# A change to a kernel

A Trainium2 kernel in raw Bass. Each change is traced through the code before it is run; then its result is given, and at the end why.

## The inputs

From the reference program:

~~~python
kernel_name = 'mk_early_fusion_embed_d1_tok_img1024_r4_f2f66d'
~~~

The reference program's inputs, by name, type and shape:

~~~text
x: float32 [32, 3, 96, 96]
x_txt: int32 [32, 77]
L0_tok_ln1_g: float32 [768]
L0_tok_ln1_b: float32 [768]
L0_tok_W_proj: float32 [768, 256]
L0_tok_b_proj: float32 [256]
L0_tok_ln2_g: float32 [256]
L0_tok_ln2_b: float32 [256]
L0_tok_cls_token: float32 [1, 1, 256]
L0_tok_pos_emb: float32 [1, 37, 256]
L0_txt_coeff_weight: float32 [50257, 4]
L0_txt_base_embed_weight: float32 [4, 256]
L0_txt_lang_bias: float32 [4, 256]
L0_attn_wq: float32 [256, 256]
L0_attn_wk: float32 [256, 256]
L0_attn_wv: float32 [256, 256]
L0_attn_wo: float32 [256, 256]
L0_ffn_gw1: float32 [64, 256]
L0_ffn_gb1: float32 [64]
L0_ffn_gw2: float32 [8, 64]
L0_ffn_gb2: float32 [8]
L0_ffn_qWm: float32 [256, 256]
L0_ffn_qU: float32 [8, 256, 16]
L0_ffn_qS: float32 [8, 16]
L0_ffn_qV: float32 [8, 16, 256]
L0_ffn_qb: float32 [256]
L0_ffn_kWm: float32 [256, 256]
L0_ffn_kU: float32 [8, 256, 16]
L0_ffn_kS: float32 [8, 16]
L0_ffn_kV: float32 [8, 16, 256]
L0_ffn_kb: float32 [256]
L0_ffn_vWm: float32 [256, 256]
L0_ffn_vU: float32 [8, 256, 16]
L0_ffn_vS: float32 [8, 16]
L0_ffn_vV: float32 [8, 16, 256]
L0_ffn_vb: float32 [256]
L0_ffn_oWm: float32 [256, 256]
L0_ffn_oU: float32 [8, 256, 16]
L0_ffn_oS: float32 [8, 16]
L0_ffn_oV: float32 [8, 16, 256]
L0_ffn_ob: float32 [256]
~~~

## The kernel

This version passes the check below. Parts that the changes do not touch are left out, as marked.

~~~python
from contextlib import ExitStack
import concourse.bass as bass
from concourse import mybir
F32 = mybir.dt.float32
F32R = mybir.dt.float32r
I32 = mybir.dt.int32
U32 = mybir.dt.uint32
ALU = mybir.AluOpType
ACT = mybir.ActivationFunctionType
AX = mybir.AxisListType
B = 32
D = 256
KC = D // 128
# ... lines 14 to 18 left out
PD = CH * PATCH * PATCH
PCH = PD // 128
TXT = 77
IMG = NP + 1
T = TXT + IMG
G = 4
GT = G * T
NG = B // G
# ... lines 27 to 31 left out
NC = NB + 1
# ... lines 33 to 35 left out
E, R, GH = 8, 16, 64
ER = E * R
# ... lines 38 to 40 left out
Q_SCALE = HD ** -0.5
PROJ = ("q", "k", "v", "o")
ROW_TILE = 32
ROW_TILES = 128 // ROW_TILE
# ... lines 45 to 51 stand in the diff
        self.sem, self.per_group, self.unit, self.first = sem, per_group, unit, first
    def wait(self, eng, g, n):
        done = self.per_group * (g - self.first) + n + 1
        if done > 0:
            eng.wait_ge(self.sem, self.unit * done)
# ... lines 57 to 61 left out
    def wait(self, eng, g, n):
        self.of(g).wait(eng, g, n)
def is_mixture(g):
    return g >= NG
def sample(g, s):
    return G * (g % NG) + s
def span(g):
    return slice(G * (g % NG), G * (g % NG) + G)
def blocks_of(g):
    return (0, 1) if g == 0 else (g + 1,)
# ... lines 72 to 78 stand in the diff
        ("WARM", 6),
        ("XT", 0), ("QK", 0, 0), ("QK", 0, 1), ("QK", 0, 2), ("QK", 0, 3), ("V", 0, 0), ("S", 0, 0), ("V", 0, 1),
        ("XT", 1),
        ("AV", 0, 0), ("S", 0, 1), ("QK", 1, 0), ("TN", 0, 0), ("QK", 1, 1), ("TC", 0, 0), ("EP", 3),
        ("AV", 0, 1), ("S", 0, 2), ("QK", 1, 2), ("TN", 0, 1), ("ET", 2), ("OUT", 0, 0), ("QK", 1, 3), ("EX", 2, 0),
# ... lines 84 to 137 left out
MIXTURE_ORDER = dict(
# ... lines 139 to 154 left out
    dve=(
        ("SX", 0, 1), ("OV", -1), ("TN", 0, 0), ("OUT", -1, 3), ("M", 0, 2), ("QK", 1, 0), ("OM", -1, 0), ("TC", 0, 0),
        ("QK", 1, 1), ("MX", 0, 2), ("XT", 2),
        ("SX", 0, 2), ("TN", 0, 1), ("OUT", 0, 0), ("M", 0, 3), ("QK", 1, 2), ("OM", -1, 1), ("TC", 0, 1), ("QK", 1, 3),
        ("MX", 0, 3),
        ("SX", 0, 3), ("G", 2, 1), ("TN", 0, 2), ("OUT", 0, 1), ("M", 1, 0), ("OM", -1, 2), ("TC", 0, 2),
        ("MX", 1, 0), ("LN", 3),
        ("SX", 1, 0), ("G", 2, 2), ("XV", 2, 0), ("TN", 0, 3), ("OUT", 0, 2), ("M", 1, 1), ("OM", -1, 3),
# ... lines 163 to 169 stand in the diff
    pe=(
        ("AV", 0, 0), ("S", 0, 1), ("OV", -1), ("QK", 1, 0), ("TN", 0, 0), ("M", 0, 2), ("OM", -1, 0), ("TC", 0, 0),
        ("QK", 1, 1), ("MT", 0, 2),
        ("AV", 0, 1), ("S", 0, 2), ("QK", 1, 2), ("TN", 0, 1), ("M", 0, 3), ("OM", -1, 1), ("TC", 0, 1), ("QK", 1, 3),
        ("MT", 0, 3),
# ... lines 175 to 217 left out
LAST = 2 * NG - 1
# ... lines 219 to 246 left out
def network(nc, A, k, out):
    with ExitStack() as c:
        def sb(name, shape, dt=F32):
            return c.enter_context(nc.sbuf_tensor(name, shape, dt))
        def psum(name, shape):
            return c.enter_context(nc.psum_tensor(name, shape, F32))
        def sem(name):
            return c.enter_context(nc.semaphore(name))
        def event(name, per_group=1, unit=1, first=0):
# ... lines 256 to 262 stand in the diff
        mask = sb("mask", [T, T])
        nhalf = sb("nhalf", [128, G])
        iota = sb("iota", [G, E], I32)
        iotaf = sb("iotaf", [G, E])
        h1 = sb("h1", [GH + 1, G])
        gw1T = sb("gw1T", [128, KC, GH])
        gw2T = sb("gw2T", [GH + 1, E])
        gb1 = sb("gb1", [GH, 1])
        cols = sb("cols", [128, NCOLS])
# ... lines 272 to 281 stand in the diff
        pve = sb("pve", [128, BLOCKS])
        prs = sb("prs", [128, BLOCKS])
        ystat = sb("ystat", [128, BLOCKS, 6])
        ymv = sb("ymv", [128, BLOCKS, 2])
# ... lines 286 to 294 left out
        with ExitStack() as first:
            coefT = [first.enter_context(nc.sbuf_tensor(f"coefT{p}", [3 * NC, GATHERS * 128], F32R)) for p in range(2)]
# ... lines 297 to 303 left out
        def col(name, n=None):
            first, count = COLS[name]
            return cols[:, first:first + count] if n is None else cols[:, first + n:first + n + 1]
# ... lines 307 to 315 left out
        xnT = [sb(f"xnT{p}", [128, KC, GT], F32R) for p in range(2)]
        xnT_low = [sb(f"xnT_low{p}", [128, KC, GT], F32R) for p in range(2)]
# ... lines 318 to 326 left out
        xvs = [sb(f"xvs{n}", [128, GT]) for n in range(3)]
# ... lines 328 to 332 left out
        with ExitStack() as first:
            def early(name, shape, dt=F32):
                return first.enter_context(nc.sbuf_tensor(name, shape, dt))
# ... lines 336 to 349 left out
        topi = sb("topi", [G, 8], U32)
# ... lines 351 to 354 left out
        gval = sb("gval", [G, 2])
# ... lines 356 to 367 left out
        w_upper, w_lower = sem("w_upper"), sem("w_lower")
        last_out_filled, last_res_ready = (Event(sem(n), G, first=LAST) for n in ("last_out_filled", "last_res_ready"))
        o_upper, o_lower, rows_clear = sem("o_upper"), sem("o_lower"), sem("rows_clear")
        lin_lower = sem("lin_lower")
        xt_filled, xnT_ready, low_ready = event("xt_filled", KC), event("xnT_ready", KC), event("low_ready", KC)
# ... lines 373 to 375 left out
        v_filled, v_ready = event("v_filled", 2), event("v_ready", 2)
# ... lines 377 to 380 left out
        tc_filled, ctxT_ready = event("tc_filled", G), event("ctxT_ready", G)
        out_filled, res_ready = event("out_filled", G), event("res_ready", G)
        def mixture_event(name, per_group=1, unit=1):
            return event(name, per_group, unit, NG)
# ... lines 385 to 391 stand in the diff
        ov_filled, xvo_high_ready = mixture_event("ov_filled"), mixture_event("xvo_high_ready")
        xvo_ready = mixture_event("xvo_ready", G)
        ctx_high_ready, ctx_low_ready = mixture_event("ctx_high_ready", KC * G), mixture_event("ctx_low_ready", KC * G)
        m_filled, max_done = mixture_event("m_filled", 2 * G), mixture_event("max_done", 2 * G)
# ... lines 396 to 401 stand in the diff
        base_loaded, cls_loaded, idx_loaded = sem("base_loaded"), sem("cls_loaded"), sem("idx_loaded")
        gathered = [sem(f"gathered{p}") for p in range(2)]
        consts, ident_ready = sem("consts"), sem("ident_ready")
        two_ready, wg_ready, wsum_filled, wsum_ready = sem("two_ready"), sem("wg_ready"), sem("wsum_filled"), sem("wsum_ready")
# ... lines 406 to 416 left out
        def ring(*use):
            return psA[turns[use]]
# ... lines 419 to 432 left out
        def run(engine, part, after=None):
            last = None
            for i, name, g, args in steps_of(engine):
                if after is not None and last is not None and i != last and last in after:
                    after[last]()
                last = i
                part[name](g, *args)
        with nc.Block() as block:
            @block.tensor
            def _(pe):
# ... lines 443 to 451 left out
                def split_products(w, w_at, x, x_at, weights_stay):
                    wh, wl = upper[w][w_at], lower[w][w_at]
                    xh, xl = xnT[x][x_at], xnT_low[x][x_at]
                    pairs = ((wh, xl), (wl, xh), (wh, xh))
                    return list(pairs) if weights_stay else [(b, a) for a, b in pairs]
                def accumulate(ps, *products, first=True, last=True):
                    for n, (lhsT, rhs) in enumerate(products):
                        mm = nc.tensor.matmul(ps, lhsT, rhs, start=first and n == 0,
                                              stop=last and n == len(products) - 1)
                    return mm
                def XT(g):
                    for kc in range(KC):
# ... lines 464 to 466 left out
                        for s in range(G):
                            mm = nc.tensor.transpose(ps[:, s * T:(s + 1) * T],
                                                     xn[:, s, kc * 128:(kc + 1) * 128], ident[0:T, 0:T])
                        mm.then_inc(xt_filled.sem, 1)
                def QK(g, n):
                    mix = is_mixture(g)
                    ps = next_a(("QK", g, n, 0), full_ready if mix else qk_relu, g, n)
                    tensor, cc = divmod(n, KC)
                    name = "qk"[tensor]
                    if n == 0:
# ... lines 477 to 482 stand in the diff
                    for kc in range(KC):
                        products += split_products(w, (slice(None), kc, cols), g % 2, (slice(None), kc), True)
# ... lines 485 to 491 stand in the diff
                    ps = next_a(("V", g, n, 0), v_ready, g, n)
                    w = "mT_v" if mix else "lw_v"
                    if mix:
                        xvs_ready.wait(pe, g, 2)
                    for i in range(2):
                        cols = slice((2 * n + i) * T, (2 * n + i + 1) * T)
                        products = []
# ... lines 499 to 505 stand in the diff
                    cols = slice(s * T, (s + 1) * T)
                    for cc in range(KC):
                        for r in range(ROW_TILES):
                            rows = slice(r * ROW_TILE, (r + 1) * ROW_TILE)
                            mm = nc.tensor.matmul(
# ... lines 511 to 513 left out
                            if cc == KC - 1 and r % 2 == 1:
                                mm.then_inc(filled.sem, 1)
                def S(g, s):
# ... lines 517 to 522 left out
                    if mix:
                        mwide_ready.wait(pe, g, s)
                        for r in range(ROW_TILES):
                            rows = slice(r * ROW_TILE, (r + 1) * ROW_TILE)
# ... lines 527 to 530 left out
                def M(g, s):
# ... lines 532 to 536 left out
                def MT(g, s):
# ... lines 538 to 541 left out
                def G_(g, n):
# ... lines 543 to 546 left out
                                   ).then_inc(h1_filled.sem, 1)
                    elif n == 1:
                        ps = next_a(("G", g, n, 0), top_ready, g, 1)
                        h1_ready.wait(pe, g, 0)
                        nc.tensor.matmul(ps[0:G, 0:E], h1[:], gw2T[:], start=True, stop=True
# ... lines 552 to 573 stand in the diff
                        v_ready.wait(pe, g, s // 2)
                    for p in range(2):
                        probs_ready.wait(pe, g, 2 * s + p)
                        for cc in range(KC):
                            for r in (2 * p, 2 * p + 1):
                                for par in range(2):
                                    h = cc * HALF_HEADS + 2 * r + par
                                    mm = nc.tensor.matmul(
# ... lines 582 to 584 left out
                    mm.then_inc(av_filled.sem, 1)
                def TN(g, s):
                    fill("N", ctx_ready, g, s)
                    avT_ready.wait(pe, g, s)
                    for n in range(4):
                        mm = nc.tensor.transpose(psN[0:T, n * 128:(n + 1) * 128], avT[:, n], ident[:])
                    mm.then_inc(tn_filled.sem, 1)
                def TC(g, s):
# ... lines 593 to 596 left out
                    for kc in range(KC):
                        mm = nc.tensor.transpose(
# ... lines 599 to 601 left out
                    mm.then_inc(tc_filled.sem, 1)
# ... lines 603 to 605 left out
                def OV(g):
# ... lines 607 to 610 left out
                    products = []
# ... lines 612 to 614 left out
                    accumulate(ps[:, 0:GT], *products).then_inc(ov_filled.sem, 1)
# ... lines 616 to 622 left out
                def OS(g, s):
                    ps = next_a(("OS", g, s, 0), xvo_ready, g, s)
                    cols = slice(s * T, (s + 1) * T)
                    ctx_low_ready.wait(pe, g, KC * s + KC - 1)
                    products = []
# ... lines 628 to 630 left out
                    accumulate(ps[:, 0:T], *products).then_inc(ov_filled.sem, 1)
                def OM(g, s):
# ... lines 633 to 636 left out
                    cols = slice(s * T, (s + 1) * T)
                    products = []
# ... lines 639 to 642 left out
                    products = split_operands("uT_o", slice(None), xvo_high[:, cols], xvo_low[:, cols])
                    accumulate(out_bank(g, s)[0:T, 0:D], *products, first=False).then_inc(produced(g).sem, 1)
                def EP(blk):
# ... lines 646 to 650 left out
                    if blk == 0:
                        pe.wait_ge(wg_ready, PCH)
# ... lines 653 to 667 left out
                def ET(g):
                    q = g // 2
                    for n, (first, last) in enumerate(TURNS):
                        ps = next_a(("ET", g, n), coefT_ready, q, n)
                        cp_ready.wait(pe, q, 1)
                        for m in range(first, last):
                            mm = nc.tensor.transpose(ps[0:3 * NC, (m - first) * 128:(m - first + 1) * 128],
                                                     cparts[q % 2][:, m].rearrange("p a n -> p (a n)"), ident[:])
                        mm.then_inc(et_filled.sem, 1)
                def EX(g, n):
# ... lines 678 to 681 left out
                    for i in range(2):
                        first = (G * (g % 2) + 2 * n + i) * TXT
                        mm = nc.tensor.matmul(ps[0:TXT, i * D:(i + 1) * D], coefT[g // 2 % 2][:, first:first + TXT],
                                              bases[:], start=True, stop=True)
                    mm.then_inc(ex_filled.sem, 1)
# ... lines 687 to 689 left out
                accumulate(psO[0:2, 0:D], *((two[:, kc], wraw[:, kc]) for kc in range(PCH))).then_inc(wsum_filled, 1)
# ... lines 691 to 693 left out
            def _(act):
# ... lines 695 to 699 left out
                def QK(g, n):
                    ps = ring("QK", g, n, 0)
                    tensor, cc = divmod(n, KC)
# ... lines 703 to 708 left out
                    else:
                        full_ready.wait(act, g, n - 2)
                        nc.scalar.activation(expo[n % 2][:], ps[:, 0:GT], ACT.Exp)
                        nc.scalar.activation(relu[n % 2][:], ps[:, 0:GT], ACT.Relu).then_inc(qk_relu.sem, 1)
                def V(g, n):
                    v_filled.wait(act, g, n)
# ... lines 715 to 724 left out
                def G_(g, n):
# ... lines 726 to 729 left out
                    else:
                        gate.wait(act, g, 1)
# ... lines 732 to 736 left out
                def TC(g, s):
# ... lines 738 to 742 left out
                    for kc in range(KC):
                        nc.scalar.activation(ctx_high[:, kc, s * T:(s + 1) * T], psN[:, kc * T:(kc + 1) * T], ACT.Identity,
                                             bias=col("bias_v", kc)).then_inc(ctx_high_ready.sem, 1)
# ... lines 746 to 760 left out
                def EX(g, n):
                    ex_filled.wait(act, g, n)
                    at = hid[0:TXT, sample(g, 2 * n):sample(g, 2 * n) + 2]
                    nc.scalar.activation(at.rearrange("p b e -> p (b e)"), ring("EX", g, n, 0)[0:TXT], ACT.Copy
                                         ).then_inc(text_ready.sem, 1)
                def split(layer, names):
                    for n in names:
                        nc.scalar.activation(upper[layer + n][:], plain[layer + n][:], ACT.Copy).then_inc(w_upper, 1)
                def SPLIT(_):
                    act.wait_ge(lin_loaded, 16 * 3)
                    split("lw_", "qkv")
                def split_mT():
                    act.wait_ge(mix_loaded, 16 * MIXES)
                    split("mT_", "qkv")
                def store_last_image():
                    b = sample(LAST, G - 1)
# ... lines 777 to 784 stand in the diff
                        nc.scalar.activation(upper[n][:], plain[n][:], ACT.Copy).then_inc(o_upper, 1)
                act.wait_ge(cols_loaded, 16)
                for n, name in enumerate(("g1", "b1")):
                    nc.scalar.activation(two[:, :, n], col(name), ACT.Copy).then_inc(two_ready, 1)
                nc.scalar.mul(bias_qs[:], col("bias_q"), Q_SCALE).then_inc(init_act, 1)
                act.wait_ge(w_loaded, 16 * 2)
                for kc in range(1, PCH, 2):
                    nc.scalar.activation(wg[:, kc], wraw[:, kc], ACT.Copy, scale=col("g1", kc)).then_inc(wg_ready, 1)
                act.wait_ge(wsum_filled, 1)
                nc.scalar.activation(gb_rows[:], psO[0:2, 0:D], ACT.Copy).then_inc(wsum_ready, 1)
                act.wait_ge(wsum_filled, 3)
# ... lines 796 to 802 stand in the diff
                def LN(g):
                    if not is_mixture(g):
                        for blk in blocks_of(g):
                            dve.wait_ge(z_landed[blk % 2], 16 * (blk // 2 + 1))
# ... lines 807 to 809 left out
                    for s in range(G):
                        nc.vector.bn_stats(stat[:, s], hid[:, sample(g, s)]).then_inc(ln_stats.sem, 1)
# ... lines 812 to 816 left out
                    nc.vector.tensor_scalar(ve[:], mv[:, :, 1], LN_EPS, None, ALU.add).then_inc(ln_var.sem, 1)
                    nc.vector.tensor_scalar(mneg[:], mv[:, :, 0], -1.0, None, ALU.mult).then_inc(ln_var.sem, 1)
                def QK(g, n):
                    if not is_mixture(g):
                        tensor, cc = divmod(n, KC)
                        qk_relu.wait(dve, g, n)
                        nc.vector.scalar_tensor_tensor(full[tensor][g % 2][:, cc], expo[n % 2][:], 1.0, relu[n % 2][:],
                                                       ALU.min, ALU.add).then_inc(full_ready.of(g).sem, 1)
# ... lines 825 to 832 left out
                def M(g, s):
# ... lines 834 to 843 left out
                def MX(g, s):
# ... lines 845 to 849 left out
                def XT(g):
                    for kc in range(KC):
                        ps = ring("XT", g, kc)
                        xnT_ready.wait(dve, g, kc)
                        nc.vector.tensor_tensor(xnT_low[g % 2][:, kc], ps[:, 0:GT], xnT[g % 2][:, kc].bitcast(F32),
                                                ALU.subtract).then_inc(low_ready.sem, 1)
                        if is_mixture(g):
                            nc.vector.tensor_reduce(pooled[:, kc], ps[:, 0:GT].rearrange("p (s t) -> p s t", s=G),
                                                    AX.X, ALU.add).then_inc(pool_ready.sem, 1)
                def G_(g, n):
                    ps = ring("G", g, n, 0)
                    if n == 1:
# ... lines 862 to 881 stand in the diff
                    ps = psN[0:T].rearrange("p (h w) -> p h w", w=VW)
                    sums = ps[:, :, HD]
                    if not is_mixture(g):
                        nc.vector.tensor_scalar(den[:], sums, DEN_EPS, None, ALU.add).then_inc(den_ready.sem, 1)
# ... lines 886 to 889 left out
                    nc.vector.tensor_tensor(ctxt[:], ps[:, :, 0:HD], rden[:].unsqueeze(2).broadcast_to([T, HEADS, HD]),
                                            ALU.mult).then_inc(ctx_ready.sem, 1)
                def TC(g, s):
                    if is_mixture(g):
                        cols = slice(s * T, (s + 1) * T)
                        ctx_high_ready.wait(dve, g, KC * s + KC - 1)
                        for kc in range(KC):
                            nc.vector.scalar_tensor_tensor(
                                ctx_low[:, kc, cols], psN[:, kc * T:(kc + 1) * T], col("bias_v", kc),
                                ctx_high[:, kc, cols].bitcast(F32), ALU.add, ALU.subtract).then_inc(ctx_low_ready.sem, 1)
                def OV(g):
# ... lines 901 to 908 left out
                    for s in range(G):
                        cols, b = slice(s * T, (s + 1) * T), sample(g, s)
                        nc.vector.scalar_tensor_tensor(
                            xvo_low[:, cols], ps[:, cols], cT[:, 3, b:b + 1], xvo_high[:, cols].bitcast(F32),
                            ALU.mult, ALU.subtract).then_inc(xvo_ready.sem, 1)
                def OUT(g, s):
                    add_output(g, s, psO)
                def add_output(g, s, bank):
                    hb = hid[:, sample(g, s)]
                    produced(g).wait(dve, g, s)
                    nc.vector.tensor_tensor(hb, bank[0:T, 0:D], hb, ALU.add).then_inc(summed(g).sem, 1)
                def OM(g, s):
# ... lines 921 to 923 left out
                def OS(g, s):
                    ps = ring("OS", g, s, 0)
                    cols, b = slice(s * T, (s + 1) * T), sample(g, s)
# ... lines 927 to 930 left out
                    nc.vector.scalar_tensor_tensor(
                        xvo_low[:, cols], ps[:, 0:T], cT[:, 3, b:b + 1], xvo_high[:, cols].bitcast(F32),
                        ALU.mult, ALU.subtract).then_inc(xvo_ready.sem, 1)
                def clear_rows():
                    for rows in mrow_later:
                        nc.vector.memset(rows[:], 0.0).then_inc(rows_clear, 1)
                    dve.wait_ge(rows_clear, 2)
                def TS(g, n):
                    q = g // 2
                    at = gath[:, q]
                    wide = [128, GATHERS, NB]
                    if n == 0:
                        dve.wait_ge(gathered[q % 2], 16 * GATHERS * (q // 2 + 1))
                        nc.vector.tensor_reduce(cmax[:], at, AX.X, ALU.max).then_inc(ts.sem, 1)
# ... lines 945 to 949 left out
                    nc.vector.tensor_reduce(csum[:], at, AX.X, ALU.add).then_inc(ts.sem, 1)
# ... lines 951 to 999 left out
                def EZ(blk):
                    zb = z[blk % 2]
                    nc.vector.scalar_tensor_tensor(zb[:], zb[:], ymv[:, blk, 0:1], row("g2"), ALU.subtract,
                                                   ALU.mult).then_inc(zn_ready.sem, 1)
# ... lines 1004 to 1009 left out
                def BASES(_):
                    dve.wait_ge(prep, 2)
                    nc.vector.tensor_scalar(bscale[:], bscale[:], float(D) ** 0.5, 0.1, ALU.mult, ALU.max).then_inc(prep, 1)
                    nc.vector.tensor_scalar(blow[:], blow[:], -1.0, None, ALU.mult).then_inc(prep, 1)
                    dve.wait_ge(base_loaded, 16)
                    nc.vector.tensor_tensor(b15[:], braw[:, 0], braw[:, 1], ALU.add).then_inc(prep, 1)
                    dve.wait_ge(prep, 5)
                    nc.vector.tensor_scalar(b15[:], b15[:], bscale[:, 0:1], None, ALU.mult).then_inc(prep, 1)
                    dve.wait_ge(cls_loaded, 32)
                    nc.vector.tensor_tensor(cls[:, 0], cls[:, 0], cls[:, 1], ALU.add).then_inc(cls_ready, 1)
# ... lines 1020 to 1024 left out
                def BIAS(_):
                    dve.wait_ge(rows_loaded, 16)
                    dve.wait_ge(wsum_filled, 3)
                    nc.vector.tensor_tensor(ybias[:], psO[:, 0:D], row("bproj"), ALU.add).then_inc(wsum_ready, 1)
                def QM(g, cc):
                    full_ready.wait(dve, g, cc)
# ... lines 1031 to 1034 left out
                def LNX(g):
                    ln_rstd.wait(dve, g, 1)
                    for s in range(G // 2, G):
                        nc.vector.tensor_scalar(xn[:, s], hid[:, sample(g, s)], rstd[:, s:s + 1], shiftn[:, s:s + 1],
                                                ALU.mult, ALU.add).then_inc(xn_ready.sem, 1)
# ... lines 1040 to 1057 left out
                nc.vector.tensor_reduce(
                    minus_slot[:], ident[:].rearrange("p (r w) -> p w r", r=ROW_TILES)[:, 0:2 * SLOTS].rearrange(
                        "p (c w) r -> p w r c", c=2), AX.XY, ALU.add).then_inc(init_dve, 1)
# ... lines 1061 to 1063 left out
                nc.vector.tensor_reduce(blow[:], ident[0:3 * NC, 2 * NC:3 * NC], AX.X, ALU.add).then_inc(prep, 1)
# ... lines 1065 to 1067 left out
                nc.vector.tensor_scalar(minus_slot[:], minus_slot[:], -1.0, None, ALU.mult).then_inc(init_dve, 1)
# ... lines 1069 to 1071 left out
                for kc in range(0, PCH, 2):
                    nc.vector.tensor_scalar(wg[:, kc], wraw[:, kc], col("g1", kc), None, ALU.mult).then_inc(wg_ready, 1)
# ... lines 1074 to 1077 left out
            def _(pool):
                def LN(g):
# ... lines 1080 to 1083 left out
                    nc.gpsimd.tensor_tensor(shiftn[:], mneg[:], rstd[:], ALU.mult).then_inc(ln_rstd.sem, 1)
                def halves(g, tensor, cc, ready):
                    full_ready.wait(pool, g, KC * tensor + cc)
# ... lines 1087 to 1090 left out
                def QM(g, cc):
                    halves(g, 0, cc, qhalf_ready)
                def KM(g, cc):
                    halves(g, 1, cc, khalf_ready)
                def G_(g, n):
                    def chained(e, ins):
                        ins.then_inc(gate.sem, 1)
                        gate.wait(pool, g, e)
                    top_ready.wait(pool, g, 1)
# ... lines 1100 to 1102 left out
                    chained(2, nc.gpsimd.tensor_scalar(gden[:], gexp[:], 1.0, None, ALU.add))
                    chained(3, nc.gpsimd.tensor_tensor(gval[:, 0:1], gden[:], minus1[:], ALU.pow))
                    chained(4, nc.gpsimd.tensor_tensor(gval[:, 1:2], gexp[:], gval[:, 0:1], ALU.mult))
                    for i in range(2):
                        chained(5 + i, nc.gpsimd.tensor_scalar(
# ... lines 1108 to 1113 stand in the diff
                    nc.gpsimd.tensor_tensor(hg, hg, row("ob")[0:T].unsqueeze(1).broadcast_to([T, G, D]), ALU.add
                                            ).then_inc(hob_ready.sem, 1)
                def GA(g):
                    q = g // 2
                    if q == 0:
                        pool.wait_ge(idx_loaded, 16)
                    for n in range(GATHERS):
                        nc.gpsimd.indirect_dma_start(
                            gath[:, q, n], None, A["coeff"],
                            bass.IndirectOffsetOnAxis(ap=idx[:, q, n:n + 1], axis=0)).then_inc(gathered[q % 2], 16)
                def EW(blk):
# ... lines 1125 to 1130 left out
                    nc.gpsimd.tensor_tensor(pos, pos, row("b2"), ALU.add).then_inc(pos_ready.sem, 1)
                def EV(blk):
# ... lines 1133 to 1135 left out
                def weight_rest(n, name):
                    pool.wait_ge(w_upper, n + 1)
                    nc.gpsimd.tensor_tensor(lower[name][:], plain[name][:], upper[name][:].bitcast(F32), ALU.subtract
                                            ).then_inc(w_lower, 1)
                def MASK(_):
# ... lines 1141 to 1150 left out
                def later_constants():
                    nc.gpsimd.memset(h1[:], 1.0).then_inc(init_pool, 1)
                    nc.gpsimd.memset(minus1[:], -1.0).then_inc(init_pool, 1)
                    nc.gpsimd.iota(iota[:], pattern=[[1, E]], base=0, channel_multiplier=0).then_inc(init_pool, 1)
# ... lines 1155 to 1163 stand in the diff
                        nc.gpsimd.tensor_tensor(lower[name][:], plain[name][:], upper[name][:].bitcast(F32), ALU.subtract
                                                ).then_inc(o_lower, 1)
                def rests_mT():
                    for n, w in enumerate("qkv"):
                        weight_rest(3 + n, "mT_" + w)
                pool.dma_start(idx[:], A["idx"]).then_inc(idx_loaded, 16)
                nc.gpsimd.memset(ident[:], 0.0).then_inc(consts, 1)
                pool.wait_ge(consts, 1)
                nc.gpsimd.affine_select(out=ident[:], in_=ident[:], compare_op=ALU.not_equal, fill=1.0, base=0,
# ... lines 1173 to 1180 stand in the diff
                    sp.dma_start(xin[blk % RING][:], A["xin"][blk]).then_inc(x_loaded[blk % RING], 16)
                def place_block(blk):
                    z_ready.wait(sp, blk, 0)
                    first = TXT + 1
                    to = hid[first + MAIN:T] if blk == 0 else hid[first:first + MAIN, span(blk - 1)]
                    sp.dma_start(to.rearrange("t b e -> t (b e)"), z[blk % 2][:]).then_inc(z_landed[blk % 2], 16)
                def store(rows, bs):
                    to = out[bs, IMG:T] if rows.start < TXT else out[bs, rows.start - TXT:rows.stop - TXT]
                    sp.dma_start(to.rearrange("b t d -> t b d"), hid[rows, bs]).then_inc(stored, 16)
                sp.dma_start(cols[:], A["cols"]).then_inc(cols_loaded, 16)
                for n in range(2):
                    part = slice(n * PCH // 2, (n + 1) * PCH // 2)
                    sp.dma_start(wraw[:, part], A["w_proj"][:, part]).then_inc(w_loaded, 16)
                load_block(0)
                for n in range(2):
                    sp.dma_start(cls[:, n], A["cls"][n].partition_broadcast(B)).then_inc(cls_loaded, 16)
                sp.dma_start(braw[:], A["bases"]).then_inc(base_loaded, 16)
                sp.dma_start(rows[:], A["rows"].partition_broadcast(128)).then_inc(rows_loaded, 16)
                load_block(1)
                load_block(2)
                for n in "qkv":
                    sp.dma_start(plain["lw_" + n][:], A["lw_" + n]).then_inc(lin_loaded, 16)
                sp.wait_ge(cls_ready, 1)
                sp.dma_start(hid[TXT:TXT + 1], cls[:, 0]).then_inc(cls_landed, 16)
                place_block(0)
                place_block(1)
                for p in range(2):
                    sp.wait_ge(z_landed[p], 16)
                load_block(3)
                place_block(2)
                load_block(4)
                sp.dma_start(plain["lw_o"][:], A["lw_o"]).then_inc(wo_loaded, 16)
# ... lines 1213 to 1223 stand in the diff
                assert (mixes, rests) == (MIXES, RESTS)
                load_block(6)
                for blk in range(4, BLOCKS):
                    place_block(blk)
                    if blk + RING < BLOCKS:
# ... lines 1229 to 1235 stand in the diff
                        n_stores += 1
                for s in range(G):
                    summed(LAST).wait(sp, LAST, s)
                    b = sample(LAST, s)
                    for part in parts[:1] if s == G - 1 else parts:
                        store(part, slice(b, b + 1))
                        n_stores += 1
                n_stores += 2
# ... lines 1244 to 1250 stand in the diff
            with nc.sbuf_tensor(name, shape, F32) as first:
                pass
            return first, place(f"{name}_lower", shape, F32R)
        k["hid"] = place("hid", [T, B, D])
        k["ident"] = place("ident", [128, 128])
        k["plain"]["lw_o"] = place("lw_o", [128, KC, D])
# ... lines 1257 to 1268 stand in the diff
            if n == "q":
                k["upper"]["mT_o"] = place("mT_o_upper", [128, KC, D], F32R)
            elif n == "k":
                k["upper"]["vT_o"] = place("vT_o_upper", [128, KC, ER], F32R)
                k["upper"]["uT_o"] = place("uT_o_upper", [ER, D], F32R)
            else:
                k["xvo_high"] = place("xvo_high", [128, KC * D], F32R)
        with nc.sbuf_tensor("wraw", [128, PCH, D], F32) as k["wraw"]:
            pass
        for n in "qkv":
# ... lines 1279 to 1289 stand in the diff
    import concourse.bacc as bacc
    from concourse.bass_utils import run_bass_kernel_spmd
    nc = bacc.Bacc("TRN2", target_bir_lowering=False, num_devices=1)
    given = {name.removeprefix("L0_"): np.asarray(value) for name, value in inputs.items()}
    laid = {}
    def chunks(a):
        return a.reshape(-1, 128, a.shape[-1]).transpose(1, 0, 2)
# ... lines 1297 to 1311 left out
    table = np.stack([np.concatenate([given["txt_base_embed_weight"], lang[2:3]]),
                      np.concatenate([lang, np.zeros_like(lang[2:3])])], axis=1)
    laid["bases"] = np.concatenate([table] * 3)
    tokens = np.pad(given["x_txt"].reshape(NG // 2, PAIR), ((0, 0), (0, GATHERS * 128 - PAIR)))
    laid["idx"] = tokens.reshape(NG // 2, GATHERS, 128).transpose(2, 0, 1)
    laid["coeff"] = given["txt_coeff_weight"]
# ... lines 1318 to 1325 stand in the diff
    arrays, aps = {}, {}
    for name, value in laid.items():
        a = np.ascontiguousarray(value)
        arrays[f"in_{name}"] = a
# ... lines 1330 to 1333 left out
~~~

## The check

Each version is built for the chip and then run in the instruction-level simulator with its race detector on. The run must end, and the outputs must be finite and agree with the reference within bounds. A version can fail by a data race, a semaphore race, a deadlock, NaN or inf, wrong values, a read of memory that it has not written, or a refusal by the build. The simulator fills memory that was never written with NaN and refuses most reads of bytes that still belong to an earlier tile.

## Change 1, to the kernel above

~~~diff
--- before.py
+++ after.py
@@ -45,7 +45,9 @@
 SLOTS = 2 * KC
 COLS = dict(g1=(0, PCH), b1=(PCH, PCH), bias_q=(12, KC), bias_k=(14, KC), bias_v=(16, KC), svals=(18, 4))
 NCOLS = 22
-MIXES, RESTS = 8, 7
+MIXES, RESTS = 5, 4
+SEL = G * 2 * R
+VSEL, USEL = 3 * KC * R, 3 * D + 3
 ROWS = ("bproj", "g2", "b2", "ob")
 class Event:
     def __init__(self, sem, per_group=1, unit=1, first=0):
@@ -72,7 +74,7 @@
 PAIRED = ("GA", "TS", "TE", "ET")
 BY_BLOCK = ("EP", "ES", "EA", "EZ", "EW", "EV")
 LINEAR_ONLY = ("ET", "EX", "TS", "TE", "GA", "OUT")
-MIXTURE_ONLY = ("HB", "G", "XV", "M", "MT", "MX", "KM", "OV", "OM")
+MIXTURE_ONLY = ("HB", "XP", "G", "XV", "M", "MT", "MX", "KM", "OV", "OM")
 FIRST_ORDER = dict(
     pe=(
         ("EP", 0), ("PICK", 0), ("EP", 1), ("EP", 2), ("ET", 0), ("EX", 0, 0), ("EX", 0, 1), ("EX", 1, 0), ("EX", 1, 1),
@@ -163,7 +165,7 @@
         ("TC", 0, 3), ("XV", 2, 1), ("XV", 2, 2), ("MX", 1, 1),
     ),
     pool=(
-        ("QM", 1, 0), ("QM", 1, 1), ("KM", 1, 0), ("KM", 1, 1), ("G", 2, 1), ("LN", 3), ("HB", 1),
+        ("QM", 1, 0), ("QM", 1, 1), ("XP", 2), ("KM", 1, 0), ("KM", 1, 1), ("G", 2, 1), ("LN", 3), ("HB", 1),
     ),
 )
 BEFORE_LAST_ORDER = dict(
@@ -256,7 +258,7 @@
             return Event(sem(name), per_group, unit, first)
         def layer_event(name, per_group):
             return LayerEvent(sem(f"{name}_lin"), sem(f"{name}_mix"), per_group)
-        hid, ident, upper, lower, plain, u_w = (k[n] for n in ("hid", "ident", "upper", "lower", "plain", "uT"))
+        hid, ident, upper, lower, plain, v_sel = (k[n] for n in ("hid", "ident", "upper", "lower", "plain", "v_sel"))
         wraw, wg, xvo_high, xvo_low, gwide, cT = (
             k[n] for n in ("wraw", "wg", "xvo_high", "xvo_low", "gwide", "cT"))
         v_ext = [sb(f"v_ext{p}", [T, G, HEADS, VW]) for p in range(2)]
@@ -272,10 +274,14 @@
         rows = sb("rows", [128, len(ROWS), D])
         bias_qs = sb("bias_qs", [128, KC])
         two = sb("two", [128, PCH, 2])
-        wsum = sb("wsum", [128, D])
-        ybias = sb("ybias", [128, D])
-        yt = sb("yt", [128, D])
-        z = [sb(f"z{n}", [128, D]) for n in range(2)]
+        with ExitStack() as first:
+            wsum, ybias, yt, *z = (first.enter_context(nc.sbuf_tensor(name, [128, D], F32))
+                                   for name in ("wsum", "ybias", "yt", "z0", "z1"))
+        x_plain = sb("x_plain", [128, KC, GT])
+        w_sel = sb("w_sel", [128, 3, G])
+        gown = sb("gown", [G, G, 2, R])
+        sb("z_rest", [128, 5 * D - KC * GT - 3 * G - SEL])
+        u_sel = [sb(f"u_sel{p}", [SEL, USEL]) for p in range(2)]
         pstat = sb("pstat", [128, BLOCKS, 2, 6])
         pmv = sb("pmv", [128, BLOCKS, 2])
         pneg = sb("pneg", [128, BLOCKS])
@@ -385,7 +391,7 @@
         khalf_ready = mixture_event("khalf_ready", KC)
         pool_ready, h1_filled = mixture_event("pool_ready", KC), mixture_event("h1_filled")
         h1_ready, lg_filled = mixture_event("h1_ready"), mixture_event("lg_filled")
-        top_ready, gate = mixture_event("top_ready", 2), mixture_event("gate", 9)
+        top_ready, gate = mixture_event("top_ready", 2), mixture_event("gate", 10)
         gexp_ready = mixture_event("gexp_ready")
         gt_filled, cT_ready = mixture_event("gt_filled"), mixture_event("cT_ready", 4)
         xv_filled, xvs_ready = mixture_event("xv_filled", 3), mixture_event("xvs_ready", 3)
@@ -396,6 +402,8 @@
         mt_filled, mwide_ready = mixture_event("mt_filled", G), mixture_event("mwide_ready", G)
         hob_ready, stored = mixture_event("hob_ready"), sem("stored")
         mpart = mixture_event("mpart", 2 * G)
+        v_selected, u_selected = mixture_event("v_selected", 2 * G, 16), mixture_event("u_selected", 2 * G, 16)
+        x_ready = mixture_event("x_ready")
         w_loaded, cols_loaded, rows_loaded = sem("w_loaded"), sem("cols_loaded"), sem("rows_loaded")
         x_loaded, wo_loaded = [sem(f"x_loaded{n}") for n in range(RING)], sem("wo_loaded")
         lin_loaded, mix_loaded, rest_loaded = sem("lin_loaded"), sem("mix_loaded"), sem("rest_loaded")
@@ -477,6 +485,8 @@
                         low_ready.wait(pe, g, KC - 1)
                         if g == 0:
                             pe.wait_ge(lin_lower, 3)
+                        if g == NG:
+                            pe.wait_ge(w_lower, 3)
                     cols = slice(cc * 128, (cc + 1) * 128)
                     w = ("mT_" if mix else "lw_") + name
                     products = []
@@ -485,7 +495,7 @@
                     if mix:
                         if cc == 0:
                             xvs_ready.wait(pe, g, tensor)
-                        products.append((u_w[name][:, cols], xvs[tensor][:]))
+                        products.append((u_sel[g % 2][:, tensor * D + cc * 128:tensor * D + (cc + 1) * 128], xvs[tensor][:]))
                     accumulate(ps[:, 0:GT], *products).then_inc(qk_filled.sem, 1)
                 def V(g, n):
                     mix = is_mixture(g)
@@ -499,7 +509,7 @@
                         for kc in range(KC):
                             products += split_products(w, (slice(None), kc), g % 2, (slice(None), kc, cols), False)
                         if mix:
-                            products.append((xvs[2][:, cols], u_w["v"][:]))
+                            products.append((xvs[2][:, cols], u_sel[g % 2][:, 2 * D:3 * D]))
                         mm = accumulate(ps[0:T, i * D:(i + 1) * D], *products)
                     mm.then_inc(v_filled.sem, 1)
                 def heads(g, s, stays, moves, filled, first):
@@ -552,22 +562,22 @@
                                          ).then_inc(lg_filled.sem, 1)
                     else:
                         ps = next_a(("G", g, n, 0), cT_ready, g, 3)
-                        gate.wait(pe, g, 8)
-                        nc.tensor.transpose(ps[:, 0:G], gwide[:].rearrange("p e r -> p (e r)"), ident[0:G, 0:G]
+                        gate.wait(pe, g, 9)
+                        nc.tensor.transpose(ps[:, 0:G], gwide[:].rearrange("p e r -> p (e r)"), ident[0:G, 0:G])
+                        nc.tensor.transpose(ps[:, G:2 * G], gown[:].rearrange("p s k r -> p (s k r)"), ident[0:G, 0:G]
                                             ).then_inc(gt_filled.sem, 1)
                 def XV(g, n):
                     ps = next_a(("XV", g, n, 0), xvs_ready, g, n)
-                    if g == NG and n == 0:
-                        pe.wait_ge(w_lower, 6)
-                        pe.wait_ge(mix_loaded, 16 * MIXES)
-                        pe.wait_ge(rest_loaded, 16 * RESTS)
                     if n == 0:
-                        low_ready.wait(pe, g, KC - 1)
-                    products = []
+                        x_ready.wait(pe, g, 0)
+                        v_selected.wait(pe, g, 2 * G - 1)
                     for kc in range(KC):
-                        at = (slice(None), kc)
-                        products += split_products("vT_" + PROJ[n], at, g % 2, at, True)
-                    accumulate(ps[:, 0:GT], *products).then_inc(xv_filled.sem, 1)
+                        for s in range(G):
+                            at = (n * KC + kc) * R
+                            mm = nc.tensor.matmul(ps[2 * R * s:2 * R * (s + 1), 0:T],
+                                                  v_sel[:, 2 * s:2 * s + 2, at:at + R], x_plain[:, kc, s * T:(s + 1) * T],
+                                                  start=kc == 0, stop=kc == KC - 1, skip_group_check=True)
+                    mm.then_inc(xv_filled.sem, 1)
                 def AV(g, s):
                     fill("O", avT_ready, g, s)
                     if s % 2 == 0:
@@ -777,8 +787,7 @@
                     last_res_ready.wait(act, LAST, G - 1)
                     for first, last in ((0, IMG - 1), (IMG - 1, IMG)):
                         act.dma_start(out[b, first:last], hid[TXT + first:TXT + last, b]).then_inc(stored, 16)
-                def split_vT():
-                    split("vT_", "qkv")
+                def rest_landed():
                     act.wait_ge(rest_loaded, 16 * RESTS)
                 def split_o():
                     for n in ("mT_o", "vT_o", "uT_o"):
@@ -796,7 +805,7 @@
                 nc.scalar.activation(wsum[:], psN[:, 0:D], ACT.Copy).then_inc(wsum_ready, 1)
                 act.wait_ge(init_act, 1)
                 run("act", dict(XT=XT, QK=QK, V=V, SX=SX, G=G_, AV=AV, TC=TC, LNX=LNX, TE=TE, ET=ET, EX=EX,
-                                SPLIT=SPLIT), {2: split_mT, 3: split_vT, 6: split_o})
+                                SPLIT=SPLIT), {2: split_mT, 3: rest_landed, 6: split_o})
                 store_last_image()
             @block.vector
             def _(dve):
@@ -862,20 +871,25 @@
                         lg_filled.wait(dve, g, 0)
                         nc.vector.max(top[:], ps[0:G, 0:E]).then_inc(top_ready.sem, 1)
                         top_ready.wait(dve, g, 0)
+                        u_selected.wait(dve, g - 1, 2 * G - 1)
                         nc.vector.max_index(topi[:], top[:], ps[0:G, 0:E]).then_inc(top_ready.sem, 1)
                     else:
                         gt_filled.wait(dve, g, 0)
-                        for i in range(4):
-                            nc.vector.tensor_scalar(cT[:, i, span(g)], ps[:, 0:G], col("svals", i), None,
-                                                    ALU.mult).then_inc(cT_ready.sem, 1)
+                        nc.vector.tensor_scalar(cT[:, 3, span(g)], ps[:, 0:G], col("svals", 3), None,
+                                                ALU.mult).then_inc(cT_ready.sem, 1)
+                        u_selected.wait(dve, g, 2 * G - 1)
+                        xvs_ready.wait(dve, g - 1, 2)
+                        for i in range(3):
+                            nc.vector.tensor_scalar(w_sel[:, i], ps[:, G:2 * G], u_sel[g % 2][:, 3 * D + i:3 * D + i + 1],
+                                                    None, ALU.mult).then_inc(cT_ready.sem, 1)
                 def XV(g, n):
                     xv_filled.wait(dve, g, n)
                     if n == 0:
                         cT_ready.wait(dve, g, 3)
                     nc.vector.tensor_tensor(
                         xvs[n][:].rearrange("p (b t) -> p b t", b=G),
-                        ring("XV", g, n, 0)[:, 0:GT].rearrange("p (b t) -> p b t", b=G),
-                        cT[:, n, span(g)].unsqueeze(2).broadcast_to([128, G, T]), ALU.mult
+                        ring("XV", g, n, 0)[:, 0:T].unsqueeze(1).broadcast_to([128, G, T]),
+                        w_sel[:, n].unsqueeze(2).broadcast_to([128, G, T]), ALU.mult
                     ).then_inc(xvs_ready.sem, 1)
                 def TN(g, s):
                     tn_filled.wait(dve, g, s)
@@ -1108,6 +1122,14 @@
                             gsel[:, i], iotaf[:], topf[:, i:i + 1], gval[:, i:i + 1], ALU.is_equal, ALU.mult))
                     chained(7, nc.gpsimd.tensor_tensor(gates[:], gsel[:, 0], gsel[:, 1], ALU.add))
                     chained(8, nc.gpsimd.tensor_copy(gwide[:], gates[:].unsqueeze(2).broadcast_to([G, E, R])))
+                    chained(9, nc.gpsimd.tensor_tensor(
+                        gown[:], gval[:].unsqueeze(1).unsqueeze(3).broadcast_to([G, G, 2, R]),
+                        ident[0:G, 0:G].unsqueeze(2).unsqueeze(3).broadcast_to([G, G, 2, R]), ALU.mult))
+                def XP(g):
+                    low_ready.wait(pool, g, KC - 1)
+                    xv_filled.wait(pool, g - 1, 2)
+                    nc.gpsimd.tensor_tensor(x_plain[:], xnT[g % 2][:].bitcast(F32), xnT_low[g % 2][:].bitcast(F32), ALU.add
+                                            ).then_inc(x_ready.sem, 1)
                 def HB(g):
                     hg = hid[:, span(g)]
                     xn_ready.wait(pool, g, G - 1)
@@ -1155,9 +1177,6 @@
                     pool.wait_ge(init_pool, 3)
                     nc.gpsimd.tensor_copy(iotaf[:], iota[:]).then_inc(init_pool, 1)
                     pool.wait_ge(init_pool, 4)
-                def rests_vT():
-                    for n, w in enumerate("qkv"):
-                        weight_rest(6 + n, "vT_" + w)
                 def rests_o():
                     for n, name in enumerate(("mT_o", "vT_o", "uT_o")):
                         pool.wait_ge(o_upper, n + 1)
@@ -1173,8 +1192,8 @@
                                         pattern=[[-1, 128]], channel_multiplier=1).then_inc(ident_ready, 2)
                 nc.gpsimd.memset(nhalf[:], -0.5).then_inc(consts, 2)
                 pool.wait_ge(consts, 3)
-                run("pool", dict(LN=LN, QM=QM, KM=KM, G=G_, HB=HB, GA=GA, EW=EW, EV=EV,
-                                 MASK=MASK), {0: later_constants, 3: rests_mT, 4: rests_vT, 7: rests_o})
+                run("pool", dict(XP=XP, LN=LN, QM=QM, KM=KM, G=G_, HB=HB, GA=GA, EW=EW, EV=EV,
+                                 MASK=MASK), {0: later_constants, 3: rests_mT, 7: rests_o})
             @block.sync
             def _(sp):
                 def load_block(blk):
@@ -1213,11 +1232,11 @@
                 load_block(5)
                 place_block(3)
                 mixes = 0
-                for n in ("mT_o", "vT_o") + tuple(f"{w}T_{n}" for n in "qkv" for w in "vm"):
+                for n in ("mT_o", "vT_o", "mT_q", "mT_k", "mT_v"):
                     sp.dma_start(plain[n][:], A[n]).then_inc(mix_loaded, 16)
                     mixes += 1
                 rests = 0
-                for t, a in [(u_w[n], A["uT_" + n]) for n in PROJ] + [(gw1T, A["gw1T"]), (gw2T, A["gw2T"]),
+                for t, a in [(plain["uT_o"], A["uT_o"]), (gw1T, A["gw1T"]), (gw2T, A["gw2T"]),
                                                                       (gb1, A["gb1"])]:
                     sp.dma_start(t[:], a).then_inc(rest_loaded, 16)
                     rests += 1
@@ -1229,7 +1248,21 @@
                         load_block(blk + RING)
                 parts = (slice(0, TXT), slice(TXT, T - 1), slice(T - 1, T))
                 n_stores = 0
+                def select(g):
+                    top_ready.wait(sp, g, 1)
+                    xv_filled.wait(sp, g - 1, 2)
+                    v_filled.wait(sp, g - 2, 1)
+                    for s in range(G):
+                        for i in range(2):
+                            chosen = sp.value_load(topi[s:s + 1, i:i + 1], min_val=0, max_val=E - 1)
+                            at = slice((2 * s + i) * R, (2 * s + i + 1) * R)
+                            sp.dma_start(v_sel[:, 2 * s + i], A["v_sel"][chosen]).then_inc(v_selected.sem, 16)
+                            sp.dma_start(u_sel[g % 2][at], A["u_sel"][chosen]).then_inc(u_selected.sem, 16)
+                for g in range(NG, NG + 2):
+                    select(g)
                 for g in range(NG, LAST):
+                    if g + 2 <= LAST:
+                        select(g + 2)
                     res_ready.wait(sp, g, G - 1)
                     for part in parts:
                         store(part, span(g))
@@ -1244,7 +1277,7 @@
                 sp.wait_ge(stored, 16 * n_stores)
 def program(nc, A, out):
     with ExitStack() as c:
-        k = dict(plain={}, upper={}, lower={}, uT={})
+        k = dict(plain={}, upper={}, lower={})
         def place(name, shape, dt=F32):
             return c.enter_context(nc.sbuf_tensor(name, shape, dt))
         def place_in_turn(name, shape):
@@ -1257,12 +1290,12 @@
         shapes = dict(mT=[128, KC, D], vT=[128, KC, ER])
         for n in PROJ:
             for name, shape in shapes.items():
+                if name == "vT" and n != "o":
+                    continue
                 k["plain"][f"{name}_{n}"], k["lower"][f"{name}_{n}"] = place_in_turn(f"{name}_{n}", shape)
         for n in "qkv":
             k["plain"][f"lw_{n}"], k["lower"][f"lw_{n}"] = place_in_turn(f"lw_{n}", [128, KC, D])
-            k["uT"][n] = place(f"uT_{n}", [ER, D])
-        k["uT"]["o"], k["lower"]["uT_o"] = place_in_turn("uT_o", [ER, D])
-        k["plain"]["uT_o"] = k["uT"]["o"]
+        k["plain"]["uT_o"], k["lower"]["uT_o"] = place_in_turn("uT_o", [ER, D])
         for n in "qkv":
             with nc.sbuf_tensor(f"lw_{n}_upper", [128, KC, D], F32R) as k["upper"][f"lw_{n}"]:
                 pass
@@ -1279,11 +1312,10 @@
             k["upper"][f"mT_{n}"] = place(f"mT_{n}_upper", [128, KC, D], F32R)
         with nc.sbuf_tensor("wg", [128, PCH, D], F32) as k["wg"]:
             pass
-        for n in "qkv":
-            k["upper"][f"vT_{n}"] = place(f"vT_{n}_upper", [128, KC, ER], F32R)
+        k["v_sel"] = place("v_sel", [128, 2 * G, VSEL])
         k["gwide"] = place("gwide", [G, E, R])
         k["cT"] = place("cT", [128, 4, B])
-        k["xvo_low"] = place("xvo_low", [128, PCH * D - 3 * KC * ER - E * R - 4 * B], F32R)
+        k["xvo_low"] = place("xvo_low", [128, PCH * D - 2 * G * VSEL - E * R - 4 * B], F32R)
         network(nc, A, k, out)
 def kernel(**inputs):
     import numpy as np
@@ -1318,8 +1350,12 @@
     for n in PROJ:
         laid[f"lw_{n}"] = chunks(given[f"attn_w{n}"])
         laid[f"mT_{n}"] = chunks(given[f"ffn_{n}Wm"].T)
-        laid[f"vT_{n}"] = chunks(given[f"ffn_{n}V"].reshape(ER, D).T)
-        laid[f"uT_{n}"] = given[f"ffn_{n}U"].transpose(0, 2, 1).reshape(ER, D)
+    laid["vT_o"] = chunks(given["ffn_oV"].reshape(ER, D).T)
+    laid["uT_o"] = given["ffn_oU"].transpose(0, 2, 1).reshape(ER, D)
+    laid["v_sel"] = np.stack([given[f"ffn_{n}V"].reshape(E, R, KC, 128).transpose(0, 3, 2, 1) for n in "qkv"],
+                             axis=2).reshape(E, 128, VSEL)
+    laid["u_sel"] = np.concatenate([given[f"ffn_{n}U"].transpose(0, 2, 1) for n in "qkv"]
+                                   + [given[f"ffn_{n}S"][:, :, None] for n in "qkv"], axis=2)
     laid["gw1T"] = chunks(given["ffn_gw1"].T)
     laid["gw2T"] = np.concatenate([given["ffn_gw2"].T, given["ffn_gb2"][None]])
     laid["gb1"] = given["ffn_gb1"][:, None]
~~~

### Trace

1. The hunks, in diff order.
- `MIXES, RESTS` become 5 and 4. `SEL` is 4·2·16 = 128, `VSEL` 96, `USEL` 771.
- Orders: `XP` becomes mixture-only and enters the pool order as `("XP", 2)`.
- `uT` gives way to `v_sel`. `wsum, ybias, yt, z0, z1` are released, and `x_plain`, `w_sel`, `gown`, `z_rest` follow. `u_sel[0..1]` is new.
- Semaphores: `gate` has 10 per group; `v_selected` and `u_selected` have 8 per group at unit 16; `x_ready` is new.
- PE: QK waits `w_lower` 3 at `g == NG`. QK and V read `u_sel`. G adds a transpose of `gown`. XV becomes fp32 matmuls into four quadrants.
- ACT: `split_vT` becomes `rest_landed`.
- DVE: G and XV use `w_sel`, `u_sel`, `cT[:, 3]`.
- Pool: `chained(9)` and `XP` are added, `rests_vT` is removed.
- SP: fewer loads, and `select(g)` is added among the stores.
- Allocation and host layouts follow.

2. Load counts. The mix tuple has 5 names. The rest list has `uT_o`, `gw1T`, `gw2T`, `gb1`, which is 4. Both match the assert. `rest_landed` keeps the ACT wait for `rest_loaded`, and `split_mT` keeps the one for `mix_loaded`. `rests_mT` adds three to `w_lower`, so PE's 3 at QK(NG, 0) covers the mT low parts. This closes.

3. Layouts. `v_sel` on the host is E, 128, 3, KC, R, so the column is (n·KC+kc)·16+r, which equals `at = (n * KC + kc) * R`. `u_sel` is [E, 16, 3·256+3], which fits 16 partitions of 771. `gown[p,s,k,r]` is gval[p,k] when p = s, else 0. Transposed, row 32s+16k+r is nonzero only in column s. Rows of XV's `ps` hold V·x of sample s, and `w_sel` broadcast over b zeroes the other samples. The arithmetic is right.

4. XV in PSUM. For kc = 0, s = 0..3, the output starts at partition 0, 32, 64, 96, each with `start`. The Trainium skill's PSUM page says that `first_mm` clears bank × written quadrants, so each of the four groups keeps its own bits when kc = 1 arrives. All 128 rows are written before DVE reads them. The start partitions 0/32/64/96 are the legal column tiles. Whether the builder derives the tile at 96 unaided is not printed.

5. Operand legality. `gown`'s product has partition plus three free dims (4, 2, 16) in SBUF on the pool engine, with no PSUM operand. The skill gives tensor_tensor three 3-D patterns, with the partition count held separately, so it fits. The DVE scalar `u_sel[...][:, 3D+i]` is a [128, 1] fp32 pointer. XV's DVE instruction has one PSUM input and one SBUF input.

6. Released space. `x_plain` lies over `wsum`, `ybias`, `yt` and the start of `z0`. Could XP(8) write while the block steps still use them? XP waits `low_ready` of group 8, after LN(7) on DVE, which waited `z_landed` for block 8. Thus the last block is finished. The replacement fits 5·D, because 8T+12+128 is below 1280 for T up to 128. `v_sel` occupies the 768 columns of `wg` that the three vT uppers held, and its first DMA follows `top_ready` of group 8, after PE's block projections.

7. Shared DMA semaphores. Could select(9) increments satisfy a wait for group 8? For `v_selected`, select(9) waits `xv_filled.wait(sp, g - 1, 2)`, and XV(8) had waited the full 128. For `u_selected`, DVE waits for the previous group's total before `max_index` raises `top_ready`, on which select waits. The same wait protects `topi` from being overwritten. At g = 8, `done` is -8+8 = 0 and there is no wait. Closed.

8. The `u_sel` reuse: select(10) overwrites `u_sel[0]` after `v_filled.wait(sp, 8, 1)`; on PE the QK(8) products precede V(8), whose last matmul gives the increment. `w_sel` is guarded by `xvs_ready.wait(dve, g - 1, 2)`, and `cT_ready` still receives 1+3 = 4.

9. SP's order around the selects. Before the loop: select(8), select(9). With `for g in range(NG, LAST)`, NG = 8, LAST = 15:
- g = 8: select(10), then `res_ready.wait(sp, 8, 3)`, stores.
- g = 9: select(11), then `res_ready.wait(sp, 9, 3)`, and so on.
So select(11) is issued only after `res_ready` reaches 4·8+4 = 36. Who supplies the 36th increment, and when? `OUT` is in `LINEAR_ONLY`, so groups 0 to 7 give 32 through OUT. The printed increment of `summed(g).sem` is in `add_output` on DVE. For a mixture group the output step is OM, and PE's OM raises `produced(g).sem`, for which `add_output` waits. DVE's OM body is left out, but it is the DVE step that matches. OM(8, 3) is thus the 36th.

10. DVE's position of OM(8, 3). `MIXTURE_ORDER` at base 9 reads, for dve, `("OM", -1, 0)`, `("OM", -1, 1)`, `("OM", -1, 2)`, then `("SX", 1, 0), ("G", 2, 2), ("XV", 2, 0), ("TN", 0, 3), ("OUT", 0, 2), ("M", 1, 1), ("OM", -1, 3)`. With base 9, `("G", 2, 2)` is G(11, 2) and `("OM", -1, 3)` is OM(8, 3), five places later. At G(11, 2) the counter stands at 35.

11. Does G(11, 2) now need SP? The new line in the else branch is `u_selected.wait(dve, g, 2 * G - 1)`: with g = 11, done = 8·3+7+1 = 32, so the wait is for 512. select(8), select(9), select(10) give 3·8·16 = 384. The other 128 come only from select(11).

12. Does the trip before escape? Base 8: G(10, 2) needs select(10), issued in SP's g = 8 trip before any `res_ready` wait. Its own waits are `top_ready(10, 1)` from the earlier `("G", 2, 1)`, `xv_filled(9, 2)` and `v_filled(8, 1)`, all ahead of it. Bases 6 and 7 use select(8) and select(9), issued before the loop. The first blocked one is G(11, 2) at base 9.

13. Cycle: DVE sits in G(11, 2) waiting for `u_selected` ≥ 512. SP sits at `res_ready` ≥ 36 before select(11). The increment to 36 belongs to OM(8, 3), behind G(11, 2) in DVE's own stream, and a DVE wait blocks what follows. Placing select(g+2) ahead of the wait for group g does not help, since the wait for g-1 still precedes it. Before the change SP only stored here, and DVE waited on nothing from it.

14. Remaining places. Pool XP(11) waits `low_ready`, which DVE's `("XT", 2)` supplies earlier, and `xv_filled(10, 2)` from the previous base. The orders after the printed one are partly left out, but they are not reached.

15. Weighing: arithmetic, layout, PSUM groups and buffer reuse hold up. The builder's treatment of the output at partition 96 is a small risk. The SP/DVE cycle follows from fixed program orders and counts, independent of timing, so the forecast is that the run stops in group 11's gate step. The one reservation is the unseen body of DVE's OM.

Verdict before the run: it deadlocks (chance of passing: 5 in 100).

### Result

The version was refused by the build.

~~~text
AssertionError: matmul: the stationary operand (lhsT) lowers to [[768, 128], [96, 2], [1, 16]], which must be a [K, M] pattern with exactly one free dimension (got 3 dims including the partition dim); slice or rearrange lhsT so its free dims merge (the compiler back end: "RHS AP can only have one free dimension")
  line 449, in network: @block.tensor
  line 701, in _: run("pe", dict(EP=EP, ET=ET, EX=EX, XT=XT, QK=QK, V=V, S=S, M=M, MT=MT, G=G_, XV=XV, AV=AV, TN=TN,
  line 447, in run: part[name](g, *args)
  line 577, in XV: mm = nc.tensor.matmul(ps[2 * R * s:2 * R * (s + 1), 0:T],
~~~

## Trying a fix

The message says that lhsT in XV lowers to [[768, 128], [96, 2], [1, 16]]: `v_sel[:, 2 * s:2 * s + 2, at:at + R]` takes 16 columns from each of two picks, which lie VSEL = 96 elements apart. The change's layout `[128, 2 * G, VSEL]` set this off; step 3 checked only the column within one pick. One free dimension needs both picks' 32 columns at one step throughout for each (n, kc), as adjacent columns are. Making (n, kc) the outer free index supplies that, in the tile, both DMA sides and the host array. The other printed stationary operands merge. Once built, the cycle of steps 9 to 13 would remain, because select(11) stands behind `res_ready` for group 8. It has to stand ahead, so the lead becomes three groups.

~~~diff
--- before.py
+++ after.py
@@ -574,7 +574,7 @@
                     for kc in range(KC):
                         for s in range(G):
-                            at = (n * KC + kc) * R
+                            at = n * KC + kc
                             mm = nc.tensor.matmul(ps[2 * R * s:2 * R * (s + 1), 0:T],
-                                                  v_sel[:, 2 * s:2 * s + 2, at:at + R], x_plain[:, kc, s * T:(s + 1) * T],
+                                                  v_sel[:, at, 2 * R * s:2 * R * (s + 1)], x_plain[:, kc, s * T:(s + 1) * T],
                                                   start=kc == 0, stop=kc == KC - 1, skip_group_check=True)
                     mm.then_inc(xv_filled.sem, 1)
@@ -1257,11 +1257,11 @@
                             chosen = sp.value_load(topi[s:s + 1, i:i + 1], min_val=0, max_val=E - 1)
                             at = slice((2 * s + i) * R, (2 * s + i + 1) * R)
-                            sp.dma_start(v_sel[:, 2 * s + i], A["v_sel"][chosen]).then_inc(v_selected.sem, 16)
+                            sp.dma_start(v_sel[:, :, at], A["v_sel"][chosen]).then_inc(v_selected.sem, 16)
                             sp.dma_start(u_sel[g % 2][at], A["u_sel"][chosen]).then_inc(u_selected.sem, 16)
-                for g in range(NG, NG + 2):
+                for g in range(NG, NG + 3):
                     select(g)
                 for g in range(NG, LAST):
-                    if g + 2 <= LAST:
-                        select(g + 2)
+                    if g + 3 <= LAST:
+                        select(g + 3)
                     res_ready.wait(sp, g, G - 1)
                     for part in parts:
@@ -1313,5 +1313,5 @@
         with nc.sbuf_tensor("wg", [128, PCH, D], F32) as k["wg"]:
             pass
-        k["v_sel"] = place("v_sel", [128, 2 * G, VSEL])
+        k["v_sel"] = place("v_sel", [128, 3 * KC, SEL])
         k["gwide"] = place("gwide", [G, E, R])
         k["cT"] = place("cT", [128, 4, B])
@@ -1354,5 +1354,5 @@
     laid["uT_o"] = given["ffn_oU"].transpose(0, 2, 1).reshape(ER, D)
     laid["v_sel"] = np.stack([given[f"ffn_{n}V"].reshape(E, R, KC, 128).transpose(0, 3, 2, 1) for n in "qkv"],
-                             axis=2).reshape(E, 128, VSEL)
+                             axis=2).reshape(E, 128, 3 * KC, R)
     laid["u_sel"] = np.concatenate([given[f"ffn_{n}U"].transpose(0, 2, 1) for n in "qkv"]
                                    + [given[f"ffn_{n}S"][:, :, None] for n in "qkv"], axis=2)
~~~

The stationary slice becomes 32 adjacent columns, and the tile keeps 6 · 128 = 768 elements, so the space total holds. select(11) now precedes the wait for OM(8, 3); its own waits are met before G(11, 2), since DVE's TN(9, 2) already implies V(9, 1). Each select(g + 3) keeps its buffer guards. The risks are the output at partition 96, the runtime-indexed DMA with three dimensions, and faults that the refusal hid. Chance of passing: 50 in 100.

The patched version passed the check.

The run confirms that the merged operand builds, the output at partition 96 included, and that the whole patch passes; it was not run on a chip. The patch cures the refusal. The larger lead was not tested alone, so the cycle it addresses is not proven. It gives up contiguous `v_sel` copies, now 16-element runs, and lets group 8's stores wait for `select(11)`. Moving `("OM", -1, 3)` ahead of `("G", 2, 2)` would likely serve instead, but PE's matching order is left out.

## Why change 1 failed

The rule comes from the build: outside DoubleRow mode, a matmul's lhsT may have one free dimension besides its partitions once its free dimensions are merged. The two nested dimensions here, [96, 2] and [1, 16], would merge only if the outer step, 96, equalled the inner count times the inner step, 16. Before the change, `split_products` took each `vT_` operand at one `kc`, a contiguous run of 128, so there was nothing to merge. The patch's lines that raise the lead of `select` have no part in curing this refusal.

On a chip. The build refuses this version, so no program exists and nothing reaches a chip.

The trace in hindsight. Step 5, "Operand legality", missed it. It checked `gown`, the DVE scalar and XV's DVE operands, but not the new matmul's lhsT; step 4 looked only at that matmul's output. Step 3 had already written the column order n, kc, r, so the block length and the distance between picks were at hand.

Steps 9 to 13 argued a second fault, the SP/DVE cycle. The patched version issues `select(8)` to `select(10)` before the loop and `select(11)` in the first trip ahead of the `res_ready` wait, which would break that cycle. Its pass fits the argument but does not prove it: no run reached the cycle itself, and a refusal in the build comes ahead of it in any case.

Step 5 also judged a pool instruction by an instruction layout given for the Vector engine. Step 3 names the wrong broadcast: `w_sel[:, n].unsqueeze(2)` is broadcast over t, and it is the PSUM operand that is broadcast over b; the product is still as step 3 says. Step 15 counted the layout among what holds up and forecast a stop at run time, but the `v_sel` layout is what the build refused.

To carry over. When a change makes a matmul read its stationary operand as a slice across more than one free axis, write out its step and count pairs and check that they merge into one (outer step = inner count × inner step) before studying any runtime order.
